# A change to a kernel

A Trainium2 kernel in raw Bass for eight cores. Each change is traced through the code before it is run; then its result is given, and at the end why.

## The inputs

From the reference program:

~~~python
kernel_name = 'mk_early_fusion_embed_d1_tok_img768_r4_5ec75c'
~~~

The reference program's inputs, by name, type and shape, before any split over the cores:

~~~text
x: float32 [32, 3, 96, 96]
x_txt: int32 [32, 128]
mask_BS_i1_0: int32 [32, 128]
L0_tok_gamma: float32 [3840]
L0_tok_beta: float32 [3840]
L0_tok_W: float32 [3840, 192]
L0_tok_b: float32 [192]
L0_txt_emb_word: float32 [8000, 192]
L0_txt_emb_pos: float32 [1024, 192]
L0_txt_emb_ln_s: float32 [192]
L0_txt_emb_ln_b: float32 [192]
L0_txt_Wq: float32 [4, 192, 192]
L0_txt_bq: float32 [4, 192]
L0_txt_Wk: float32 [4, 192, 192]
L0_txt_bk: float32 [4, 192]
L0_txt_Wv: float32 [4, 192, 192]
L0_txt_bv: float32 [4, 192]
L0_txt_Wo: float32 [4, 192, 192]
L0_txt_bo: float32 [4, 192]
L0_txt_ln1_s: float32 [4, 192]
L0_txt_ln1_b: float32 [4, 192]
L0_txt_W1: float32 [4, 192, 768]
L0_txt_b1: float32 [4, 768]
L0_txt_W2: float32 [4, 768, 192]
L0_txt_b2: float32 [4, 192]
L0_txt_ln2_s: float32 [4, 192]
L0_txt_ln2_b: float32 [4, 192]
L0_attn_Wi: float32 [192, 384]
L0_attn_bi: float32 [384]
L0_attn_Wconv: float32 [192, 4]
L0_attn_bconv: float32 [192]
L0_attn_Wdt: float32 [192, 192]
L0_attn_bdt: float32 [192]
L0_attn_WB: float32 [192, 3072]
L0_attn_bB: float32 [3072]
L0_attn_WC: float32 [192, 3072]
L0_attn_bC: float32 [3072]
L0_attn_A_log: float32 [192, 16]
L0_attn_D: float32 [192]
L0_attn_Wo: float32 [192, 192]
L0_attn_bo: float32 [192]
L0_ffn_slot_params: float32 [192, 8, 4]
L0_ffn_scale: float32 []
L0_ffn_W_down: float32 [8, 192, 24]
L0_ffn_b_down: float32 [8, 24]
L0_ffn_W_up: float32 [8, 24, 192]
L0_ffn_b_up: float32 [8, 192]
~~~

## The kernel

This version passes the check below. Parts that the changes do not touch are left out, as marked.

~~~python
from contextlib import ExitStack
import numpy as np
import concourse.bass as bass
from concourse import mybir
ALU = mybir.AluOpType
ACT = mybir.ActivationFunctionType
AX = mybir.AxisListType
F32 = mybir.dt.float32
BF16 = mybir.dt.bfloat16
F16 = mybir.dt.float16
I32 = mybir.dt.int32
P = 128
# ... lines 13 to 17 left out
S = 128
# ... lines 19 to 21 left out
NH = 12
DH = D // NH
# ... lines 24 to 29 left out
MASKED = -2.0 ** 50
# ... lines 31 to 34 left out
Q_SCALE = DH ** -0.5 / W_SCALE
SLOTS = 32
# ... lines 37 to 40 left out
ROW_GROUP = (1, 3, 0, 2)
# ... lines 42 to 134 left out
class SsmWeights:
# ... lines 136 to 144 left out
    def stage_buffers(self, sb):
        self.stage = sb("stage", [P, self.N_BUF, 3, self.COLUMNS])
        self.high = sb("high", [P, self.N_BUF, self.COLUMNS], F16)
    def piece(self, i):
        name, w = (("wB", self.wB), ("wC", self.wC))[i // (self.N_PIECES // 2)]
        c = i % (self.N_PIECES // 2) * self.COLUMNS
        return name, w, slice(c, c + self.COLUMNS)
    def load(self, sp, i):
        name, _, at = self.piece(i)
        w, st = self.io[name][:, at], self.stage[:, i % self.N_BUF]
# ... lines 155 to 161 left out
    def make_high(self, act, i):
        _, w, at = self.piece(i)
        self.wait_loaded(act, i)
        self.nc.scalar.mul(w[:, 0, at], self.stage[:, i % self.N_BUF, 0], W_SCALE)
        self.nc.scalar.mul(w[:, 2, at], self.stage[:, i % self.N_BUF, 1], W_SCALE)
        self.nc.scalar.mul(self.high[:, i % self.N_BUF], self.stage[:, i % self.N_BUF, 2], self.low_scale[:, 0:1]).then_inc(self.high_done, 1)
    def make_low(self, dve, i, part):
        _, w, at = self.piece(i)
        dve.wait_ge(self.high_done, i + 1)
        st, vector = self.stage[:, i % self.N_BUF], self.nc.vector
        if part == 0:
            vector.scalar_tensor_tensor(w[:, 1, at], st[:, 0], W_SCALE, w[:, 0, at], ALU.mult, ALU.subtract)
        else:
            vector.scalar_tensor_tensor(w[:, 3, at], st[:, 2], W_SCALE, self.high[:, i % self.N_BUF], ALU.mult, ALU.subtract).then_inc(self.low_done, 1)
def text_encoder(nc, io, sem, H, consts, weights, ssm_weights, small, key_bias, f_h, image_placed):
    ident, ident_bf, half, q_scale = (consts[k] for k in ("ident", "ident_bf", "half", "q_scale"))
    with ExitStack() as ctx:
# ... lines 179 to 182 left out
        xT16 = sb("xT16", [P, 2, 4, S], F16)
        v_sb = sb("v_sb", [P, 2, NH // 2, 3 * DH])
        ones_v = sb("ones_v", [P, 3 * DH])
        oT0, oT1 = sb("oT0", [P, S]), sb("oT1", [D1 + 1, S])
        log_den = sb("log_den", [P, 2, S])
        r_den0, r_den1 = sb("r_den0", [P, S]), sb("r_den1", [D1, S])
        xres = sb("xres", [P, 2, D])
        stats = sb("stats", [P, 6])
        mv = sb("mv", [P, 2, 2])
        rstd = sb("rstd", [P, 2])
        var_eps = sb("var_eps", [P, 2])
        h_b2 = sb("h_b2", [P, B, D])
        score = psum("txt_scores", [P, 4, 512])
        bank = [score[:, i] for i in range(4)] + [psum(f"txt_bank{i}", [P, 512]) for i in range(4, 8)]
        q16, q_masked = sb("q16", [P, 2, 3, S], F16), sb("q_masked", [P, 3, S], F16)
        q_valid = sb("q_valid", [P, 2, 3, S], F16)
        k16 = sb("k16", [P, 2, 2, 3, S], F16)
        neg_max = sb("neg_max", [P, 4, 3])
        shift = sb("shift", [P, 4, 3, S], BF16)
        probsT = sb("probsT", [P, 4, 3, S])
        fT, fT16 = sb("fT", [P, 2, NF * S]), sb("fT16", [P, 2, 2, NF * S], F16)
        row_max, no_key = sb("row_max", [P, B]), sb("no_key", [P, B], BF16)
        valid = sb("valid", [P, B, S], F16)
        pad_row, ones_row = sb("pad_row", [1, B, S], BF16), sb("ones_row", [1, P], BF16)
        s_const = sem("txt_constants_set")
        s_nk, s_nkp, s_valid = sem("no_key_steps"), sem("no_key_spread"), sem("valid_done")
        s_xT, s_xh, s_xl = sem("xT_done"), sem("xT_high"), sem("xT_low")
        s_sc, s_max, s_shift, s_scT, s_exp = sem("scores_done"), sem("max_done"), sem("shift_done"), sem("scoresT_done"), sem("exp_done")
        s_q, s_kv = sem("q_done"), sem("kv_done")
        s_kh, s_qh = sem("k_high"), sem("q_high")
        s_qe, s_ke, s_qv = sem("q_copied"), sem("k_copied"), sem("q_valid_done")
        s_pv, s_rd, s_rl, s_oTe = sem("pv_done"), sem("reciprocal_steps"), sem("last_reciprocal"), sem("oT_done")
        s_wo, s_xadd, s_st, s_stat = sem("wo_done"), sem("attn_added"), sem("attn_bn"), sem("attn_stats")
        s_h, s_pc, s_hb = sem("attn_h_written"), sem("attn_pool_steps"), sem("h_with_b2")
        s_ag, f_ag = sem("attn_aggr"), sem("ffn_aggr")
        f_1, f_g, f_2 = sem("ffn1_done"), sem("gelu_done"), sem("ffn2_done")
        f_c, f_st, f_stat = sem("ffn_added"), sem("ffn_bn"), sem("ffn_stats")
        f_pc = sem("ffn_pool_steps")
        f_fh, f_fl = sem("gelu_high"), sem("gelu_low")
        GELU_HALVES = ((0, 512), (512, NF * S))
        LAST = B - 1
        def attn_nth(g):
            return 2 * B * (g // B) + g % B
        def ffn_nth(w):
            return 2 * B * (w // B) + B + w % B
        def ffn1_banks(w):
            first, second = ((5, 0), (1, 2), (3, 4), (1, 2))[w % B]
            return bank[first][:, 0:512], bank[second][:, 0:256]
        def ffn2_out(w):
            return bank[0 if w % B == 1 else 6][:, 0:D]
        with nc.Block() as block:
            @block.sync
            def _(sp):
                def load_attn(l):
                    sp.wait_ge(weights.attn_low_done, l)
                    weights.load_attn(sp, l)
                def load_ffn(l):
                    sp.wait_ge(weights.ffn_low_done, l)
                    weights.load_ffn(sp, l)
                def load_rows(l):
                    sp.wait_ge(s_h, B * (l - 1) + 1)
                    weights.load_attn_rows(sp, l)
                    sp.wait_ge(f_h, B * l + 1)
# ... lines 246 to 252 stand in the diff
                for l in range(1, L):
                    if l + 1 < L:
                        load_attn(l + 1)
                    ssm_weights.load(sp, 2 * l)
                    load_rows(l)
                    if l + 1 < L:
                        load_ffn(l + 1)
                    ssm_weights.load(sp, 2 * l + 1)
                small.wait_late(sp)
                sp.wait_ge(image_placed, 16 * B)
            @block.tensor
            def _(pe):
                def x_transposed(n, u, added):
                    if n:
                        pe.wait_ge(s_xl, n)
                    if added:
                        pe.wait_ge(s_xadd, added)
                    nc.tensor.transpose(bank[7][:, 0:S], H[:, u, 0:P], ident[:])
                    nc.tensor.transpose(bank[7][0:D1, S:2 * S], H[:, u, P:D], ident[:]).then_inc(s_xT, 1)
                def attn_x_transposed(g):
                    l, u = divmod(g, B)
                    pe.wait_ge(f_h, g + 1 if l else B)
                    x_transposed(attn_nth(g), u, l * B)
                def ffn_x_transposed(w):
                    l, u = divmod(w, B)
                    pe.wait_ge(s_h, w + 1)
                    x_transposed(ffn_nth(w), u, l * B + (2, 3, 3, 4)[u])
                def project_q(g):
                    l, u = divmod(g, B)
                    par = g % 2
                    w_qkv = weights.qkv[:, l % 2]
                    pe.wait_ge(s_xl, attn_nth(g) + 1)
                    if g:
                        pe.wait_ge(s_qe, g)
                    if g and u == 0:
                        pe.wait_ge(f_g, 2 * (g - 2) + 2)
                    for t in range(3):
                        for k, (a, b, rows) in enumerate(PASSES):
                            nc.tensor.matmul(bank[4][:, t * S:(t + 1) * S], w_qkv[0:rows, a, t * P:(t + 1) * P], xT16[0:rows, par, b, :],
                                             start=(k == 0), stop=(k == len(PASSES) - 1))
                    for k, (a, b, rows) in enumerate(PASSES):
                        last = nc.tensor.matmul(bank[4][:, 3 * S:3 * S + D1], xT16[0:rows, par, b, :], w_qkv[0:rows, a, 7 * P:QKV],
                                                start=(k == 0), stop=(k == len(PASSES) - 1))
                    last.then_inc(s_q, 1)
                def project_kv(g):
                    l, u = divmod(g, B)
                    par = g % 2
                    w_qkv = weights.qkv[:, l % 2]
                    pe.wait_ge(s_xl, attn_nth(g) + 1)
                    pe.wait_ge(weights.attn_low_done, l + 1)
                    if g:
                        pe.wait_ge(s_ke, g)
                    if g and u == 0:
                        pe.wait_ge(f_g, 2 * (g - B) + 1)
                    for t in (3, 4, 5):
                        for k, (a, b, rows) in enumerate(PASSES):
                            nc.tensor.matmul(bank[5][:, (t - 3) * S:(t - 2) * S], w_qkv[0:rows, a, t * P:(t + 1) * P], xT16[0:rows, par, b, :],
                                             start=(k == 0), stop=(k == len(PASSES) - 1))
                    for k, (a, b, rows) in enumerate(PASSES):
                        last = nc.tensor.matmul(bank[5][:, 3 * S:4 * S], xT16[0:rows, par, b, :], w_qkv[0:rows, a, 6 * P:7 * P],
                                                start=(k == 0), stop=(k == len(PASSES) - 1))
                    last.then_inc(s_kv, 1)
                def scores(g):
# ... lines 316 to 326 left out
                    for r0 in (0, 2):
                        for i in range(3):
                            for r in (r0, r0 + 1):
                                at = slice(32 * ROW_GROUP[r], 32 * ROW_GROUP[r] + 32)
                                last = nc.tensor.matmul(bank[r][:, i * S:(i + 1) * S], q16[at, g % 2, i, :], k16[at, g % 2, 0, i, :],
                                                        start=False, stop=True, skip_group_check=True)
                        last.then_inc(s_sc, 1)
                def scores_by_key(g, r0):
# ... lines 335 to 341 left out
                    for i in range(3):
                        for part in range(2):
                            for r in (r0, r0 + 1):
                                at = slice(32 * ROW_GROUP[r], 32 * ROW_GROUP[r] + 32)
                                last = nc.tensor.matmul(bank[r][:, i * S:(i + 1) * S], k16[at, g % 2, part, i, :], q_valid[at, g % 2, i, :],
                                                        start=False, stop=(part == 1), skip_group_check=True)
                    last.then_inc(s_scT, 1)
                def outputs(g):
# ... lines 350 to 356 left out
                    nc.tensor.matmul(bank[6][:, 2 * S:4 * S].rearrange("p (t s) -> p t s", t=2), ones_row[:],
                                     pad_row[:, u:u + 1].to_broadcast([1, 2, S]), start=True, stop=True)
                    for den, tile in ((0, 0), (1, 0), (None, 1)):
                        for odd in range(2):
                            for c in range(4):
                                pair = c if tile == 0 else 4 + c % 2
                                sums = den if tile == 0 else c // 2
                                h = 2 * pair + odd
                                r = next(r for r in range(4) if h in HEADS_OF_GROUP[r])
                                i = HEADS_OF_GROUP[r].index(h)
                                at = slice(DH * odd, DH * odd + 2 * DH)
                                out = bank[6][32 * c:32 * (c + 1), (2 * sums + tile) * S:(2 * sums + tile + 1) * S]
                                last = nc.tensor.matmul(out, ones_v[:, at] if sums else v_sb[:, g % 2, pair, at], probsT[:, r, i, :],
                                                        start=False, stop=(odd == 1), skip_group_check=True)
                    last.then_inc(s_pv, 1)
                def project_o(g):
                    l, u = divmod(g, B)
                    pe.wait_ge(s_oTe, g + 1)
                    pe.wait_ge(s_xl, attn_nth(l * B + LAST) + (1, 1, 2, 4)[u])
                    if g:
                        pe.wait_ge(s_xadd, g)
                    if u == 0:
                        weights.wait_attn_rows(pe, l)
                    nc.tensor.matmul(bank[7][:, 256:256 + D], oT0[:], weights.wo0[:, l % 2], start=True, stop=False)
                    nc.tensor.matmul(bank[7][:, 256:256 + D], oT1[:], weights.wo1[:, l % 2], start=False, stop=True).then_inc(s_wo, 1)
                def ffn1(w, chunks=(0, NF)):
                    l, u = divmod(w, B)
                    w1 = weights.w1[:, l % 2]
                    pe.wait_ge(s_xl, ffn_nth(w) + 1)
                    if u == 0 and chunks[0] == 0:
                        pe.wait_ge(weights.ffn_low_done, l + 1)
                        pe.wait_ge(s_ke, B * (l + 1))
                    elif u < 2:
                        pe.wait_ge(s_exp, 2 * B * (l + 1))
                    elif u == 2:
                        pe.wait_ge(s_exp, 2 * B * (l + 1))
                        pe.wait_ge(s_qe, B * (l + 1))
                    else:
                        pe.wait_ge(f_g, 2 * (w - 2) + 2)
                    for c in range(*chunks):
                        out = ffn1_banks(w)[c // 4][:, (c % 4) * S:(c % 4 + 1) * S]
                        for k, (a, b, rows) in enumerate(PASSES):
                            last = nc.tensor.matmul(out, w1[0:rows, a, c * P:(c + 1) * P], xT16[0:rows, w % 2, b, :],
                                                    start=(k == 0), stop=(k == len(PASSES) - 1))
                        if c in (3, NF - 1):
                            last.then_inc(f_1, 1)
                def ffn2(w):
                    l, u = divmod(w, B)
                    w2 = weights.w2[:, l % 2]
                    if u == 0:
                        pe.wait_ge(s_oTe, B * (l + 1))
                    elif u == 1:
                        pe.wait_ge(f_g, 2 * w)
                    else:
                        pe.wait_ge(f_c, w - (u == 2))
                    for c in range(NF):
                        if c in (0, 4):
                            pe.wait_ge(f_fl, 2 * w + 1 + c // 4)
                        for a, b in ((0, 0), (0, 1), (1, 0)):
                            last = nc.tensor.matmul(ffn2_out(w), fT16[:, w % 2, a, c * S:(c + 1) * S], w2[:, b, c, :],
                                                    start=(c + a + b == 0), stop=(c == NF - 1 and a == 1))
                    last.then_inc(f_2, 1)
                def rows_without_keys():
                    for u in range(B):
                        pe.wait_ge(s_nk, 2)
# ... lines 422 to 429 stand in the diff
                pe.wait_ge(s_valid, 1)
                scores(0)
                project_kv(1)
                for l in range(L):
                    g = l * B
                    project_q(g + 1)
                    if l:
                        ffn2(g - 1)
                    attn_x_transposed(g + 2)
                    scores_by_key(g, 0)
                    scores_by_key(g, 2)
                    for u in range(B - 1):
                        scores(g + u + 1)
                        outputs(g + u)
                        if u + 2 < B:
                            project_kv(g + u + 2)
                        else:
                            ffn_x_transposed(g)
                        scores_by_key(g + u + 1, 0)
                        if u + 3 < B:
                            attn_x_transposed(g + u + 3)
                        if u + 2 < B:
                            project_q(g + u + 2)
                        else:
                            ffn1(g, (0, 4))
                        scores_by_key(g + u + 1, 2)
                        project_o(g + u)
                    ffn_x_transposed(g + 1)
                    outputs(g + LAST)
                    ffn1(g, (4, NF))
                    ffn1(g + 1)
                    ffn_x_transposed(g + 2)
                    project_o(g + LAST)
                    ffn1(g + 2)
                    ffn2(g)
                    ffn_x_transposed(g + 3)
                    ffn2(g + 1)
                    ffn1(g + 3)
                    if l + 1 < L:
                        attn_x_transposed(g + B)
                    ffn2(g + 2)
                    if l + 1 < L:
                        project_kv(g + B)
                        attn_x_transposed(g + B + 1)
                        project_q(g + B)
                        project_kv(g + B + 1)
                        scores(g + B)
                    else:
                        ffn2(g + 3)
            @block.scalar
            def _(act):
                def wait_last_reader(n):
                    l, u = divmod(n, 2 * B)
                    if u < B:
                        act.wait_ge(s_q, l * B + u + 1)
                        act.wait_ge(s_kv, l * B + u + 1)
                    else:
                        act.wait_ge(f_1, 2 * (l * B + u - B) + 2)
                def x_high(n):
                    act.wait_ge(s_xT, n + 1)
                    if n >= 2:
                        wait_last_reader(n - 2)
                    nc.scalar.copy(xT16[:, n % 2, 0, :], bank[7][:, 0:S])
                    nc.scalar.copy(xT16[0:D1, n % 2, 2:4, :],
                                   bank[7][0:D1, S:2 * S].unsqueeze(1).to_broadcast([D1, 2, S])).then_inc(s_xh, 1)
                def copy_v(g, b, pairs):
                    n = pairs.stop - pairs.start
                    return nc.scalar.mul(v_sb[:, g % 2, pairs, :].rearrange("p n (b e) -> p n b e", e=DH)[:, :, 0:3:2, :],
                                         b[:, 3 * S:3 * S + 2 * DH * n].rearrange("p (n b e) -> p n b e", b=2, e=DH), 1.0 / W_SCALE)
                def high_kv(g):
                    act.wait_ge(s_kv, g + 1)
                    if g >= 2:
                        act.wait_ge(s_scT, 2 * (g - 1))
                        act.wait_ge(s_pv, g - 1)
                    nc.scalar.mul(k16[:, g % 2, 0].rearrange("p t s -> p (t s)"), bank[5][:, 0:3 * S], 1.0 / W_SCALE)
                    copy_v(g, bank[5], slice(0, 4)).then_inc(s_kh, 1)
                def high_qv(g):
                    act.wait_ge(s_q, g + 1)
                    if g:
                        act.wait_ge(s_qe, g)
                    nc.scalar.mul(q_masked[:].rearrange("p t s -> p (t s)"), bank[4][:, 0:3 * S], q_scale[:, 0:1])
                    copy_v(g, bank[4], slice(4, 6)).then_inc(s_qh, 1)
                def probabilities(g, r0):
                    act.wait_ge(s_scT, 2 * g + r0 // 2 + 1)
                    if g:
                        act.wait_ge(s_pv, g)
                    nc.scalar.activation(probsT[:, r0:r0 + 2].rearrange("p r i s -> p r (i s)"), score[:, r0:r0 + 2, 0:3 * S],
                                         ACT.Exp).then_inc(s_exp, 1)
                def denominators(g):
                    n = 2 * ((B - 1) * (g // B) + g % B)
                    act.wait_ge(s_pv, g + 1)
                    if g:
                        act.wait_ge(s_oTe, g)
                    nc.scalar.activation(log_den[:, 0], bank[6][:, 2 * S:3 * S], ACT.Ln)
                    nc.scalar.activation(log_den[D1:P, 1], bank[6][D1:P, 3 * S:4 * S], ACT.Ln).then_inc(s_rd, 1)
                    act.wait_ge(s_rd, n + 1)
                    nc.scalar.activation(r_den0[:], log_den[:, 0], ACT.Exp, scale=-1.0)
                    nc.scalar.activation(r_den1[:], log_den[D1:P, 1], ACT.Exp, scale=-1.0).then_inc(s_rd, 1)
                def gelu(w):
                    if w >= 2:
                        act.wait_ge(f_2, w - 1)
                    for k, (lo, hi) in enumerate(GELU_HALVES):
                        act.wait_ge(f_1, 2 * w + k + 1)
                        nc.scalar.activation(fT[:, w % 2, lo:hi], ffn1_banks(w)[k], ACT.Gelu, scale=1.0 / W_SCALE).then_inc(f_g, 1)
                        act.wait_ge(f_g, 2 * w + k + 1)
# ... lines 535 to 540 stand in the diff
                high_kv(1)
                for l in range(L):
                    g = l * B
                    high_qv(g + 1)
                    x_high(attn_nth(g + 2))
                    probabilities(g, 0)
                    probabilities(g, 2)
                    if l:
                        weights.ffn_high(act, l, 1)
                    if l == 1:
                        small.setup_act(act)
                    for u in range(B - 1):
                        denominators(g + u)
                        if u + 2 < B:
                            high_kv(g + u + 2)
                        else:
                            x_high(ffn_nth(g))
                        probabilities(g + u + 1, 0)
                        if u + 3 < B:
                            x_high(attn_nth(g + u + 3))
                        if u + 2 < B:
                            high_qv(g + u + 2)
                        probabilities(g + u + 1, 2)
                        if u == 0 and l + 1 < L:
                            weights.attn_high(act, l + 1)
                        if u == 1:
                            ssm_weights.make_high(act, 2 * l)
                    load_table(nc, GELU_SET)
                    x_high(ffn_nth(g + 1))
                    gelu(g)
                    x_high(ffn_nth(g + 2))
                    gelu(g + 1)
                    if l + 1 < L:
                        weights.ffn_high(act, l + 1, 0)
                    x_high(ffn_nth(g + 3))
                    gelu(g + 2)
                    ssm_weights.make_high(act, 2 * l + 1)
                    if l + 1 < L:
                        x_high(attn_nth(g + B))
                    gelu(g + 3)
                    if l + 1 < L:
                        load_table(nc, EXP_AND_LN)
                        high_kv(g + B)
                        x_high(attn_nth(g + B + 1))
                        high_qv(g + B)
                        high_kv(g + B + 1)
            @block.vector
            def _(dve):
                def x_low(n):
                    dve.wait_ge(s_xh, n + 1)
                    nc.vector.tensor_tensor(xT16[:, n % 2, 1, :], bank[7][:, 0:S], xT16[:, n % 2, 0, :], ALU.subtract)
                    nc.vector.tensor_tensor(xT16[D1:P, n % 2, 2, :], bank[7][0:D1, S:2 * S], xT16[0:D1, n % 2, 3, :],
                                            ALU.subtract).then_inc(s_xl, 1)
                def low_k(g):
                    dve.wait_ge(s_kh, g + 1)
                    nc.vector.scalar_tensor_tensor(k16[:, g % 2, 1].rearrange("p t s -> p (t s)"), bank[5][:, 0:3 * S], 1.0 / W_SCALE,
                                                   k16[:, g % 2, 0].rearrange("p t s -> p (t s)"), ALU.mult, ALU.subtract).then_inc(s_ke, 1)
                def halves_q(g):
                    dve.wait_ge(s_qh, g + 1)
                    if g >= 2:
                        dve.wait_ge(s_sc, 2 * (g - 1))
                        dve.wait_ge(s_scT, 2 * (g - 1))
# ... lines 603 to 614 left out
                    nc.vector.tensor_tensor(xres[:, u % 2, :], bank[7][:, 256:256 + D], H[:, u, :], ALU.add).then_inc(s_xadd, 1)
                def centred(par, g, stepped, aggregated, ready, scale):
                    nc.vector.bn_stats(stats[:], xres[:, par, :]).then_inc(stepped, 1)
                    dve.wait_ge(stepped, 2 * g + 1)
                    nc.vector.bn_aggr(mv[:, par, :], stats[:]).then_inc(aggregated, 1)
                    dve.wait_ge(aggregated, g + 1)
                    nc.vector.tensor_scalar(var_eps[:, par:par + 1], mv[:, par, 1:2], EPS_TXT, None, ALU.add).then_inc(ready, 1)
                    nc.vector.scalar_tensor_tensor(xres[:, par, :], xres[:, par, :], mv[:, par, 0:1], scale,
                                                   ALU.subtract, ALU.mult).then_inc(stepped, 1)
                def residual_stats(g):
                    l = g // B
                    if g % B == 0:
                        weights.wait_attn_rows(dve, l)
                    dve.wait_ge(s_xadd, g + 1)
                    centred(g % 2, g, s_st, s_ag, s_stat, weights.ln1_s[:, l % 2])
                def attention_norm(g):
                    l, u = divmod(g, B)
                    dve.wait_ge(s_st, 2 * g + 2)
                    dve.wait_ge(s_pc, g + 1)
                    nc.vector.scalar_tensor_tensor(H[:, u, :], xres[:, g % 2, :], rstd[:, g % 2:g % 2 + 1], weights.ln1_b[:, l % 2],
                                                   ALU.mult, ALU.add).then_inc(s_h, 1)
                def ffn_norm(w):
                    l, u = divmod(w, B)
                    dve.wait_ge(f_st, 2 * w + 2)
                    dve.wait_ge(f_pc, w + 1)
                    dve.wait_ge(s_hb, w + 1)
                    nc.vector.scalar_tensor_tensor(H[:, u, :], xres[:, w % 2, :], rstd[:, w % 2:w % 2 + 1], weights.ln2_b[:, l % 2],
                                                   ALU.mult, ALU.add).then_inc(f_h, 1)
                def negative_max(g, r0):
                    dve.wait_ge(s_sc, 2 * g + r0 // 2 + 1)
                    if g:
                        dve.wait_ge(s_shift, 4 * (g - 1) + r0 + 2)
                    nc.vector.tensor_reduce(neg_max[:, r0:r0 + 2, :], score[:, r0:r0 + 2, 0:3 * S].rearrange("p r (i s) -> p r i s", i=3),
                                            AX.X, ALU.max, negate=True).then_inc(s_max, 1)
                def reciprocal(g):
                    dve.wait_ge(s_pv, g + 1)
                    nc.vector.reciprocal(r_den0[:], bank[6][:, 2 * S:3 * S])
                    nc.vector.reciprocal(r_den1[:], bank[6][D1:P, 3 * S:4 * S]).then_inc(s_rl, 1)
                def normalise(g):
                    l, u = divmod(g, B)
                    if u < LAST:
                        dve.wait_ge(s_rd, 2 * (LAST * l + u) + 2)
                    else:
                        dve.wait_ge(s_rl, l + 1)
                    if g:
                        dve.wait_ge(s_wo, g)
                    nc.vector.tensor_tensor(oT0[:], bank[6][:, 0:S], r_den0[:], ALU.mult)
                    nc.vector.tensor_tensor(oT1[0:D1], bank[6][0:D1, S:2 * S], r_den1[:], ALU.mult).then_inc(s_oTe, 1)
                def gelu_low(w):
                    for k, (lo, hi) in enumerate(GELU_HALVES):
                        dve.wait_ge(f_fh, 2 * w + k + 1)
                        nc.vector.tensor_tensor(fT16[:, w % 2, 1, lo:hi], fT[:, w % 2, lo:hi], fT16[:, w % 2, 0, lo:hi], ALU.subtract).then_inc(f_fl, 1)
                def ffn_residual(w):
                    l, u = divmod(w, B)
                    par = w % 2
                    dve.wait_ge(f_2, w + 1)
                    dve.wait_ge(s_hb, w + 1)
                    if u >= 2:
                        dve.wait_ge(f_h, B + w - 1)
                    else:
                        dve.wait_ge(s_h, w + 3)
                    nc.vector.scalar_tensor_tensor(xres[:, par, :], ffn2_out(w), 1.0 / W_SCALE, h_b2[:, u, :], ALU.mult, ALU.add).then_inc(f_c, 1)
# ... lines 677 to 697 stand in the diff
                for part in range(3):
                    weights.ffn_low(dve, 0, part)
                low_k(1)
                negative_max(0, 0)
                negative_max(0, 2)
                for l in range(L):
                    g = l * B
                    halves_q(g + 1)
                    if l:
                        ffn_residual(g - 1)
                    x_low(attn_nth(g + 2))
                    if l:
                        ffn_norm(g - 1)
                    if l == 1:
                        small.setup_dve(dve)
                    for u in range(B - 1):
                        if u:
                            residual(g + u - 1)
                        negative_max(g + u + 1, 0)
                        negative_max(g + u + 1, 2)
                        if u:
                            residual_stats(g + u - 1)
                        normalise(g + u)
                        if u + 2 < B:
                            low_k(g + u + 2)
                        else:
                            x_low(ffn_nth(g))
                        if u:
                            attention_norm(g + u - 1)
                        if u == 0 and l:
                            weights.ffn_low(dve, l, 0)
                        if u == 1 and l:
                            weights.ffn_low(dve, l, 2)
                        if u + 3 < B:
                            x_low(attn_nth(g + u + 3))
                        if u + 2 < B:
                            halves_q(g + u + 2)
                        if u == 0 and l:
                            weights.ffn_low(dve, l, 1)
                        if u == 1 and l:
                            ssm_weights.make_low(dve, 2 * l - 1, 0)
                        if u == 2 and l:
                            ssm_weights.make_low(dve, 2 * l - 1, 1)
                        if u == 2 and l + 1 < L:
                            weights.attn_low(dve, l + 1, 0)
                    residual(g + LAST - 1)
                    residual_stats(g + LAST - 1)
                    x_low(ffn_nth(g + 1))
                    if l + 1 < L:
                        weights.attn_low(dve, l + 1, 1)
                    attention_norm(g + LAST - 1)
                    reciprocal(g + LAST)
                    normalise(g + LAST)
                    weights.wait_ffn_rows(dve, l)
                    gelu_low(g)
                    x_low(ffn_nth(g + 2))
                    residual(g + LAST)
                    residual_stats(g + LAST)
                    gelu_low(g + 1)
                    attention_norm(g + LAST)
                    if l == 1:
                        small.setup_slots(dve)
                    ffn_residual(g)
                    x_low(ffn_nth(g + 3))
                    ffn_norm(g)
                    ssm_weights.make_low(dve, 2 * l, 0)
                    ffn_residual(g + 1)
                    gelu_low(g + 2)
                    ffn_norm(g + 1)
                    ssm_weights.make_low(dve, 2 * l, 1)
                    if l + 1 < L:
                        x_low(attn_nth(g + B))
                    else:
                        gelu_low(g + 3)
                    ffn_residual(g + 2)
                    if l + 1 < L:
                        low_k(g + B)
                        x_low(attn_nth(g + B + 1))
                    ffn_norm(g + 2)
                    if l + 1 < L:
                        halves_q(g + B)
                        gelu_low(g + 3)
                        low_k(g + B + 1)
                        negative_max(g + B, 0)
                        negative_max(g + B, 2)
                    else:
                        ffn_residual(g + 3)
                        for part in range(2):
                            ssm_weights.make_low(dve, 2 * l + 1, part)
                        ffn_norm(g + 3)
            @block.gpsimd
            def _(pool):
                def attention_rstd(g):
                    par = g % 2
                    pool.wait_ge(s_stat, g + 1)
                    if g % B >= 2:
                        pool.wait_ge(s_h, g - 1)
                    elif g >= B:
                        pool.wait_ge(f_h, B + g - 1)
                    nc.gpsimd.tensor_tensor(rstd[:, par:par + 1], var_eps[:, par:par + 1], half[:], ALU.pow).then_inc(s_pc, 1)
                def ffn_rstd(w):
                    par = w % 2
                    pool.wait_ge(f_stat, w + 1)
                    if w % B >= 2:
                        pool.wait_ge(f_h, B + w - 1)
                    else:
                        pool.wait_ge(s_h, w + 3)
                    nc.gpsimd.tensor_tensor(rstd[:, par:par + 1], var_eps[:, par:par + 1], half[:], ALU.pow).then_inc(f_pc, 1)
                def h_plus_b2(w):
                    l, u = divmod(w, B)
                    if u == 0:
                        weights.wait_ffn_rows(pool, l)
                    pool.wait_ge(s_h, w + 1)
                    nc.gpsimd.tensor_tensor(h_b2[:, u, :], H[:, u, :], weights.b2_rows[:, l % 2], ALU.add).then_inc(s_hb, 1)
                def shifts(g, r0):
                    pool.wait_ge(s_max, 2 * g + r0 // 2 + 1)
                    if g:
                        pool.wait_ge(s_scT, 2 * (g - 1) + r0 // 2 + 1)
# ... lines 816 to 821 stand in the diff
                    shifts(g, 2)
                    if l:
                        ffn_rstd(g - 1)
                    if l == 1:
                        small.setup_pool(pool)
                    for u in range(B - 1):
                        shifts(g + u + 1, 0)
                        shifts(g + u + 1, 2)
                        if u:
                            attention_rstd(g + u - 1)
                        if u:
                            h_plus_b2(g + u - 1)
                    attention_rstd(g + LAST - 1)
                    h_plus_b2(g + LAST - 1)
                    attention_rstd(g + LAST)
                    h_plus_b2(g + LAST)
                    for u in range(B - 1):
                        ffn_rstd(g + u)
                    if l + 1 == L:
                        ffn_rstd(g + LAST)
def text_layout(x):
    def with_bias(w, b):
        return np.concatenate([w, b[:, None, :]], axis=1)
    wq = with_bias(x["L0_txt_Wq"], x["L0_txt_bq"])
    wk = with_bias(x["L0_txt_Wk"], x["L0_txt_bk"])
    wv = with_bias(x["L0_txt_Wv"], x["L0_txt_bv"])
    wq_tiles = np.zeros((L, D + 1, 3 * P), np.float32)
    wk_tiles = np.zeros((L, D + 1, 3 * P), np.float32)
    for r in range(4):
        for i, h in enumerate(HEADS_OF_GROUP[r]):
            for a in (i * P + 32 * ROW_GROUP[r], i * P + 32 * ROW_GROUP[r] + DH):
                wq_tiles[:, :, a:a + DH] = wq[:, :, DH * h:DH * h + DH]
                wk_tiles[:, :, a:a + DH] = wk[:, :, DH * h:DH * h + DH]
    wo = with_bias(x["L0_txt_Wo"], x["L0_txt_bo"])
    return dict(
        q_scale=np.where(np.arange(P) % 32 < DH, 0.0, Q_SCALE).astype(np.float32)[:, None],
        emb=x["L0_txt_emb_word"], pos=x["L0_txt_emb_pos"][:S],
        emb_ln_s=x["L0_txt_emb_ln_s"], emb_ln_b=x["L0_txt_emb_ln_b"],
        wqkv=np.concatenate([wq_tiles, wk_tiles, wv], axis=2), wo=wo,
        w1=with_bias(x["L0_txt_W1"], x["L0_txt_b1"]), w2=x["L0_txt_W2"], b2=x["L0_txt_b2"],
        ln1_s=x["L0_txt_ln1_s"], ln1_b=x["L0_txt_ln1_b"], ln2_s=x["L0_txt_ln2_s"], ln2_b=x["L0_txt_ln2_b"],
    )
PD = 16 * 16 * 15
WF = 3 * 18 * 18
CH = 108
NCH = WF // CH
N_TILES = 2
TOK_ROWS = B * N_IMG // N_TILES
def patch_embedding(nc, io, sem, H, H_img, consts, weights, small, key_bias, f_h, s_back):
    ident, half, band, q_scale = consts["ident"], consts["half"], consts["band"], consts["q_scale"]
    R = TOK_ROWS
    with ExitStack() as ctx:
        def sb(name, shape, dt=F32):
            return ctx.enter_context(nc.sbuf_tensor(name, shape, dt, side="right"))
        xw = sb("tok_x", [R, N_TILES, WF])
        w5 = sb("tok_w5", [CH, 5, NCH, D])
        g5 = sb("tok_g5", [CH, 5, NCH])
        b5 = sb("tok_b5", [CH, 5, NCH])
        w_eff = sb("tok_w_eff", [CH, NCH, D])
        mult = sb("tok_mult", [P, WF])
        ones = sb("tok_ones", [CH, P])
        b_row = sb("tok_b", [1, D])
# ... lines 884 to 899 left out
        s_gw, s_const = sem("tok_w_steps"), sem("tok_const_ready")
# ... lines 901 to 917 left out
        with nc.Block() as block:
# ... lines 919 to 947 left out
            def _(dve):
# ... lines 949 to 994 left out
                nc.vector.tensor_scalar(key_bias[:].rearrange("p b s -> p (b s)"), mask_i[:], 0.0, MASKED,
                                        ALU.is_le, ALU.mult).then_inc(s_kb, 1)
# ... lines 997 to 1021 left out
                nc.vector.tensor_copy(const_rows[:], tb[5][:, 0:D]).then_inc(s_const, 1)
                dve.wait_ge(s_const, 1)
# ... lines 1024 to 1105 left out
def core_layout(x, core):
    mine = slice(core * B, (core + 1) * B)
# ... lines 1108 to 1114 left out
        self.engine, self.semaphore, self.per, self.j, self.n = engine, semaphore, per, j, 0
# ... lines 1116 to 1119 left out
    def wait(self, n=None):
# ... lines 1121 to 1186 left out
def ssm_and_slots(nc, io, sem, H, H_img, consts, ssm_weights, small):
    wB, wC = ssm_weights.wB, ssm_weights.wC
# ... lines 1189 to 1191 left out
    with ExitStack() as ctx:
# ... lines 1193 to 1197 left out
        with ExitStack() as tmp:
# ... lines 1199 to 1237 left out
            with nc.Block() as block:
                @block.tensor
                def _(pe):
                    def one_tile(tile, bank, w0, w1, c0, x0, x1, done):
                        at = slice(c0 + tile * P, c0 + (tile + 1) * P)
                        nc.tensor.matmul(bank[:, 0:W2T], w0[:, at], x0, start=True, stop=False)
                        last = nc.tensor.matmul(bank[:, 0:W2T], w1[:, at], x1, start=False, stop=True)
# ... lines 1245 to 1319 left out
                    def scan_steps(j, first, last_pair):
# ... lines 1321 to 1324 left out
                        for n in range(UNITS):
# ... lines 1326 to 1330 left out
                            if m == UNITS // 2:
                                pe.wait_ge(ssm_weights.low_done, ssm_weights.N_PIECES)
# ... lines 1333 to 1672 left out
def slot_experts(nc, io, sem, H, H_img, xt0, xt1, c_all, pb, small):
    with ExitStack() as ctx:
# ... lines 1675 to 1684 left out
        def block_of(e):
            row = EXPERT_ROWS * (e % EXPERTS_PER_CHUNK)
            return row, e // EXPERTS_PER_CHUNK, slice(NP_ * e, NP_ * (e + 1))
        with nc.Block() as block:
# ... lines 1689 to 1696 left out
            def _(pe):
# ... lines 1698 to 1708 left out
                for b in range(B):
                    at = slice(SLOTS * b, SLOTS * (b + 1))
                    nc.tensor.matmul(pb[b][:, D:2 * D], c_all[at, N_IMG:T], y_slots[at, :], start=True, stop=True)
                    nc.tensor.matmul(pb[4 + b][0:N_IMG, 0:D], c_all[at, 0:N_IMG], y_slots[at, :], start=True, stop=True).then_inc(o_mm, 1)
# ... lines 1713 to 1768 left out
def build(nc, io):
    with ExitStack() as ctx:
# ... lines 1771 to 1788 left out
        with ExitStack() as text_ctx:
# ... lines 1790 to 1793 left out
            ssm_weights = SsmWeights(nc, right_sb, sem, io, weights.low_scale)
            ssm_weights.stage_buffers(right_sb)
            text_encoder(nc, io, sem, H, consts, weights, ssm_weights, small, key_bias, f_h, image_placed)
        ssm_and_slots(nc, io, sem, H, H_img, consts, ssm_weights, small)
def kernel(**inputs):
# ... lines 1799 to 1802 left out
    shared = {**text_layout(x), **tok_layout(x), **ssm_layout(x),
              "ident": np.eye(P, dtype=np.float32), "band": np.where(far, MASKED, 0.0).astype(np.float32)}
# ... lines 1805 to 1808 left out
    for name, a in {**shared, **own[0]}.items():
        io[name] = nc.dram_tensor(f"in_{name}", a.shape, mybir.dt.from_np(a.dtype), kind="ExternalInput").ap()
    io["out"] = nc.dram_tensor("out_h", (B, T, D), F32, kind="ExternalOutput").ap()
# ... lines 1812 to 1815 left out
~~~

## The check

Each version is built for the chip and then run in the instruction-level simulator with its race detector on. The run must end, and the outputs must be finite and agree with the reference within bounds. A version can fail by a data race, a semaphore race, a deadlock, NaN or inf, wrong values, a read of memory that it has not written, or a refusal by the build. The simulator fills memory that was never written with NaN and refuses most reads of bytes that still belong to an earlier tile.

## Change 1, to the kernel above

~~~diff
--- before.py
+++ after.py
@@ -246,7 +246,7 @@
                     weights.load_ffn_rows(sp, l)
                 load_attn(1)
                 load_ffn(1)
-                sp.wait_ge(s_const, 2)
+                sp.wait_ge(s_const, 3)
                 ssm_weights.load(sp, 0)
                 ssm_weights.load(sp, 1)
                 small.load_late(sp)
@@ -422,8 +422,8 @@
                         last = nc.tensor.matmul(bank[0][:, u * S:(u + 1) * S], no_key[:, u:u + 1].to_broadcast([P, P]), ident_bf[:],
                                                 start=True, stop=True)
                     last.then_inc(s_nkp, 1)
+                attn_x_transposed(0)
                 rows_without_keys()
-                attn_x_transposed(0)
                 project_kv(0)
                 project_q(0)
                 attn_x_transposed(1)
@@ -535,6 +535,7 @@
                         nc.scalar.copy(fT16[:, w % 2, 0, lo:hi], fT[:, w % 2, lo:hi]).then_inc(f_fh, 1)
                 act.wait_ge(s_const, 1)
                 x_high(0)
+                act.wait_ge(s_const, 2)
                 high_kv(0)
                 high_qv(0)
                 x_high(1)
@@ -677,21 +678,15 @@
                     dve.wait_ge(f_c, w + 1)
                     centred(par, w, f_st, f_ag, f_stat, weights.ln2_s[:, l % 2])
                 nc.vector.tensor_reduce(row_max[:], key_bias[:], AX.X, ALU.max).then_inc(s_nk, 1)
-                nc.vector.memset(xT16[:, :, 3], 1.0)
-                nc.vector.memset(oT1[:], 1.0)
-                nc.vector.memset(ones_row[:], 1.0)
-                nc.vector.memset(v_sb[:], 0.0)
-                nc.vector.memset(ones_v[:], 1.0).then_inc(s_const, 1)
                 dve.wait_ge(s_nk, 1)
                 nc.vector.tensor_scalar(no_key[:], row_max[:], 0.5 * MASKED, None, ALU.is_le).then_inc(s_nk, 1)
-                nc.vector.memset(ssm_weights.stage[:, :, 2], 0.0).then_inc(s_const, 1)
-                dve.wait_ge(s_const, 2)
-                nc.vector.memset(ones_v[:, DH:2 * DH], 0.0)
+                nc.vector.memset(oT1[:], 1.0)
+                nc.vector.memset(ones_row[:], 1.0).then_inc(s_const, 1)
+                x_low(0)
                 dve.wait_ge(s_nkp, 1)
                 no_keys = bank[0][:].rearrange("p (b s) -> p b s", b=B)
                 nc.vector.tensor_scalar(valid[:], no_keys, -1.0, 1.0, ALU.mult, ALU.add)
                 nc.vector.tensor_scalar(pad_row[:], no_keys[0:1], float(N_PAD), None, ALU.mult).then_inc(s_valid, 1)
-                x_low(0)
                 low_k(0)
                 halves_q(0)
                 x_low(1)
@@ -816,6 +811,12 @@
                     for r in (r0, r0 + 1):
                         nc.gpsimd.tensor_tensor(shift[:, r], key_bias[:, g % B:g % B + 1, :].to_broadcast([P, 3, S]),
                                                 neg_max[:, r].unsqueeze(2).to_broadcast([P, 3, S]), ALU.add).then_inc(s_shift, 1)
+                nc.gpsimd.memset(xT16[:, :, 3], 1.0).then_inc(s_const, 1)
+                nc.gpsimd.memset(v_sb[:], 0.0)
+                for at, value in ((slice(0, DH), 1.0), (slice(DH, 2 * DH), 0.0), (slice(2 * DH, 3 * DH), 1.0)):
+                    last = nc.gpsimd.memset(ones_v[:, at], value)
+                last.then_inc(s_const, 1)
+                nc.gpsimd.memset(ssm_weights.stage[:, :, 2], 0.0).then_inc(s_const, 1)
                 for l in range(L):
                     g = l * B
                     shifts(g, 0)
~~~

### Trace

1. The diff, hunk by hunk.
 - Sync: the wait before `ssm_weights.load(sp, 0)` goes from `s_const` 2 to 3; the buffer behind it is `ssm_weights.stage`.
 - Tensor: `attn_x_transposed(0)` (bank 7, `s_xT`) moves ahead of `rows_without_keys()` (bank 0, `s_nk`, `s_nkp`).
 - Scalar: `act.wait_ge(s_const, 2)` is added between `x_high(0)` and `high_kv(0)`; it concerns `v_sb`.
 - Vector: the memsets of `xT16[:, :, 3]`, `v_sb`, `ones_v` and `stage[:, :, 2]` go, and `dve.wait_ge(s_const, 2)` goes with them. The memsets of `oT1` and `ones_row` move after the `no_key` op, with one increment of `s_const`. `x_low(0)` moves ahead of the `s_nkp` wait.
 - GpSimd: new memsets of `xT16[:, :, 3]` (+1 on `s_const`), `v_sb`, three column blocks of `ones_v` (+1 on the last) and `stage[:, :, 2]` (+1).

2. Sync hunk and the count. The increments of `s_const` printed after the change are:
 - V1: `nc.vector.memset(ones_row[:], 1.0).then_inc(s_const, 1)`.
 - P1: `nc.gpsimd.memset(xT16[:, :, 3], 1.0).then_inc(s_const, 1)`.
 - P2: `last.then_inc(s_const, 1)` after the `ones_v` blocks.
 - P3: `nc.gpsimd.memset(ssm_weights.stage[:, :, 2], 0.0).then_inc(s_const, 1)`.
 The total is 4, while the printed waits ask for 1, 2 and 3. The numbers 1, 2, 3 match P1, P2, P3 counted alone. V1 is a fourth increment on the same semaphore from another engine. Before the change both increments came from the vector queue, so 1 and 2 named definite instructions. The question is whether V1 is ordered against P1 to P3.

3. Order of V1 against the Pool increments. Before V1 the vector engine executes `tensor_reduce(row_max...)`, `dve.wait_ge(s_nk, 1)`, the `no_key` op and the `oT1` memset. The only wait is on `s_nk`, which the vector engine itself raises. Pool's new memsets follow only function definitions in the printed stream and wait on nothing; its first wait is inside `shifts(0, 0)`. No printed wait on either side names the other. The Trainium skill's overview says that the engines are independent processors synchronised only by semaphores, so V1 may land before P1, between any two Pool increments, or after P3.

4. The scalar wait of 1. `act.wait_ge(s_const, 1)` stands before `x_high(0)`, which writes `xT16[0:D1, n % 2, 2:4, :]`. Index 3 of that range is in the bytes that P1's memset writes with 1.0. With the order V1, P1 the semaphore reads 1 while P1 may still be running or not yet begun. Could `act.wait_ge(s_xT, 1)` inside `x_high(0)` close it? It depends on the tensor transposes, which wait on `f_h`, not on Pool. The wait can therefore be met by V1 or by P1. If it passes on V1, the copy and the memset write the same `xT16` bytes with nothing between them. The suspicion stands.

5. The scalar wait of 2. `act.wait_ge(s_const, 2)` is there for `copy_v(0, bank[5], slice(0, 4))`, which writes strided parts of `v_sb`, also written by `nc.gpsimd.memset(v_sb[:], 0.0)`. The value 2 is reached by P1 + P2, or by V1 + P1. In the second case the `v_sb` memset, which follows P1, need not be finished, and zeros could overwrite copied values. `high_kv(0)` also waits on `s_kv` ≥ 1, whose chain goes through `s_xl`, `s_xh` and the ambiguous wait of 1; none of it names P2.

6. The sync wait of 3. `sp.wait_ge(s_const, 3)` can be met by V1 + P1 + P2. In that case `stage[:, :, 2]` may still be under memset when the loads are issued. Which bytes `load` writes is in left-out lines, so the data overlap is not asserted. Which increments meet the wait is plain without them.

7. Tensor hunk: does the reorder make a cycle? `attn_x_transposed(0)` waits only on `f_h` ≥ B, raised by work outside the changed lines. It raises `s_xT` to 1. `x_high(0)` then needs `s_xT` and `s_const` ≥ 1, and V1 or P1 gives that without waiting on the tensor engine. `rows_without_keys()` needs `s_nk` ≥ 2, from two vector ops ahead of `x_low(0)`. No cycle; bank 7 and bank 0 stay separate.

8. Vector hunk: `x_low(0)` waits on `s_xh` ≥ 1, which `x_high(0)` gives. The following `s_nkp` wait is met by the tensor engine after the `no_key` op. The scalar engine goes on to `high_kv(0)`, which needs `s_kv`; `project_kv(0)` needs `s_xl` ≥ 1, given by `x_low(0)`. No cycle. The removed `dve.wait_ge(s_const, 2)` ordered two overlapping `ones_v` memsets. The new three blocks `0:DH`, `DH:2*DH` and `2*DH:3*DH` are disjoint, so that wait has nothing left to order.

9. Pool operands: all new targets are SBUF tensors and the instruction is a memset. The skill's GPSIMD page lists memset among the engine's operations, and no PSUM is touched. P2 is attached to the last `ones_v` block. The skill warns that successive Pool instructions do not form a barrier between Q7 cores; completion for a whole instruction needs all eight cores, each running its share in order, so P2 does cover the earlier memsets of the same partitions. This closes, and leaves the V1 mixing as the fault.

10. Readers of `ones_row`, `oT1` and `ones_v` on the tensor engine are in `outputs`, whose opening lines are left out; nothing is claimed there. A wait in them could not repair the three printed waits, since those stand earlier on other queues.

11. Weighing. Deadlock and illegal operands find no support. The certain defect is structural: `s_const` has increments from two unordered engines, and waits at 1 and 2 can each be satisfied by different sets. It is met first at `act.wait_ge(s_const, 1)`, ahead of any access that it guards. The data races on `xT16` and `v_sb` are consequences that arise after such a wait and depend on which increment arrives first. The forecast is a semaphore race, with a data race as the second possibility.

Verdict before the run: it fails with a semaphore race (chance of passing: 4 in 100).

### Result

The version failed with a semaphore race.

~~~text
SemaphoreRace: DVE (I-4549) increments semaphore 153:txt_constants_set from 3 to 4 and is not ordered after Activation (I-3874)'s wait for it >= 1, which can be met by Pool (I-5537) (incremented it to 1) and also by this update: on hardware the wait may pass after either.
~~~

## Trying a fix

Steps 2 to 4 found it: DVE (I-4549) is V1, Pool (I-5537) is P1, and Activation (I-3874) is the wait for 1. The `ones_row` increment should go: printed `s_valid` already covers that memset, and P1 to P3 alone give 1, 2, 3.

~~~diff
--- before.py
+++ after.py
@@ -682,5 +682,5 @@
                 nc.vector.tensor_scalar(no_key[:], row_max[:], 0.5 * MASKED, None, ALU.is_le).then_inc(s_nk, 1)
                 nc.vector.memset(oT1[:], 1.0)
-                nc.vector.memset(ones_row[:], 1.0).then_inc(s_const, 1)
+                nc.vector.memset(ones_row[:], 1.0)
                 x_low(0)
                 dve.wait_ge(s_nkp, 1)
~~~

All three increments of `s_const` now come from Pool in order, so each wait names one memset. The tensor engine passes `s_valid` before it reads `ones_row`, and `oT1` reaches it through `s_oTe`. `ones_v` likely reaches it through `s_exp`, after the scalar wait for 2. A left-out wait for 4 would hang, but the old total was 2. The remaining risk is a left-out reader or an ordering fault that this one hid; a pass is likely. Chance of passing: 89 in 100.

The patched version passed the check.

The pass confirms that with Pool as the sole source of the printed increments of `s_const`, the waits of 1, 2 and 3 hold; the patched version was not run on a chip. This cures the fault, adds no wait and keeps every move of the change. The path of `ones_v` through `s_exp` was inferred past left-out lines, and no hunk was tested alone.

## Why change 1 failed

For a wait for at least a count, an increment that it did not count is safe when it is ordered after the wait or after the increments that the wait counted; the message states the first part. Before the change both increments came from the vector queue, in program order. After it V1 is ordered neither after the scalar engine's wait for 1 nor after P1, which that wait was meant to count.

A chip could be harmed (not run): if the vector increment came first, `x_high(0)` could copy into `xT16[0:D1, n % 2, 2:4, :]` while Pool's memset of index 3 is still to come, and 1.0 would overwrite data.

The trace in hindsight. Step 3 decided it, after step 2 had counted four increments against waits of 1, 2 and 3. One step is false in a detail: step 10 places the reader of `oT1` in `outputs`, but the code prints it in `project_o`, which waits on `s_oTe`, raised by the vector engine after its `oT1` memset; the verdict does not rest on this. The late zeroing of `v_sb` in step 5 holds as a possibility (not run). The data races that step 11 names are gone in the patched version, since its waits of 1 and 2 count Pool's increments only. Step 6 left the bytes of `load` open, and step 10 the start of `outputs`; the message settles neither. The pass of the patched version settles, in the simulator, that the reordering in steps 7 and 8 makes no deadlock.

To carry over. When an instruction that raises a shared semaphore moves to another engine, list every increment left on that semaphore. For each wait, check that every increment it does not count is ordered after the wait or after the increments that it counts.
